# A change to a kernel

A Trainium2 kernel in Tile. Each change is traced through the code before it is run; then its result is given, and at the end why.

## The inputs

From the reference program:

~~~python
kernel_name = 'mk_cond_resid_d1_seqx_r2_bb4d94'
~~~

The reference program's inputs, by name, type and shape:

~~~text
x: float32 [64, 128, 512]
fside_16xSxS_0: float32 [16, 128, 128]
cond_64: float32 [64, 64]
mask_BxS_bk0: bool [64, 128]
L0_cond_g_in: float32 [512]
L0_cond_null_attn_bias: float32 [16]
L0_cond_Wq: float32 [512, 1024]
L0_cond_Wkv: float32 [512, 128]
L0_cond_Wo: float32 [1024, 512]
L0_cond_g_out: float32 [512]
~~~

## The kernel

This version passes the check below. Parts that the changes do not touch are left out, as marked.

~~~python
from contextlib import ExitStack
import concourse.bass as bass
import concourse.tile as tile
from concourse import mybir
from concourse.masks import make_identity
from concourse._compat import with_exitstack
FP = mybir.dt.float32
U8 = mybir.dt.uint8
AF = mybir.ActivationFunctionType
ALU = mybir.AluOpType
AX = mybir.AxisListType
PSUM = bass.MemoryType.PSUM
# ... lines 13 to 27 left out
):
    nc = tc.nc
    B, N, DIM = x.shape
    H = attn_bias.shape[0]
    DH = w_kv.shape[1] // 2
    P = 128
    KC = DIM // P
    NC = H // 2
    HC = NC // 2
    GB = 4
    NG = B // GB
    TOK = GB * N
    KVN = 2 * DH
    Q = 32
    NQ = P // Q
    NF = NC // 2
    R8 = 2 * NF
    NL = DH
    ROW = 1 + NL + N + 1
    LK, UK = slice(1, 1 + NL), slice(1 + NL, 1 + NL + N)
    assert NQ == GB and NQ == KC
# ... lines 49 to 52 left out
    assert N == P and DH == 64 and TOK == 512
    ctx.enter_context(tc.manual_schedule())
    const = ctx.enter_context(tc.tile_pool(name="const", bufs=1))
    ps_s = ctx.enter_context(tc.tile_pool(name="ps_s", bufs=1, space=PSUM))
    ps_q = ctx.enter_context(tc.tile_pool(name="ps_q", bufs=1, space=PSUM))
    ps_y = ctx.enter_context(tc.tile_pool(name="ps_y", bufs=1, space=PSUM))
    ps_two = ctx.enter_context(tc.tile_pool(name="ps_w", bufs=1, space=PSUM))
    class Turns:
        last = 1
        def tile(self, shape, dtype, tag, name, again=False):
            if not again:
                self.last = 1 - self.last
            return ps_two.tile(shape, dtype, tag=f"{tag}{self.last}", name=name)
    ps_w = Turns()
# ... lines 67 to 72 stand in the diff
        xs[m] = wM if m == XB else pool.tile([P, DIM], FP, tag=tag, name=f"x_{m}")
        if g < 2:
            queue.dma_start(out=xs[m], in_=x[m])
        else:
            nc.sync.dma_start(
                out=xs[m], in_=x[g * GB : (g + 1) * GB, t * Q : (t + 1) * Q, :]
            )
    def load_res(b):
        pool, tag = (rp, "res")
        if b >= B - 5:
            pool, tag = (gp, "xT") if b == B - 1 else (xp, "x")
        res[b] = pool.tile([P, DIM], FP, tag=tag, name=f"res_{b}")
        nc.sync.dma_start(out=res[b], in_=x[b])
    gp = ctx.enter_context(tc.tile_pool(name="gp", bufs=2))
    def load_mask(g):
        m8s[g] = gp.tile([P, TOK], U8, tag="m8", name=f"m8_{g}", bufs=1)
        nc.sync.dma_start(
            out=m8s[g],
            in_=mask[g * GB : (g + 1) * GB].rearrange("b n -> (b n)").partition_broadcast(P),
        )
# ... lines 93 to 115 left out
    for kc in (0, 3, 2, 1):
# ... lines 117 to 147 left out
        for rows, keys, base in (
            (slice(u * DH, (u + 1) * DH), LK, 0),
            (slice(u * DH, u * DH + Q), UK, N - Q),
            (slice(u * DH + Q, (u + 1) * DH), UK, N - 2 * Q),
        ):
# ... lines 153 to 191 left out
    small = ctx.enter_context(tc.tile_pool(name="small", bufs=4))
    dp = ctx.enter_context(tc.tile_pool(name="dp", bufs=2, space=bass.MemoryType.DRAM))
    xT, qT, vr = {}, {}, {}
# ... lines 195 to 256 left out
    def norm_T(m):
        g, t = divmod(m, GB)
        if t == 0:
            xT[g] = gp.tile([P, GB, KC, N], FP, tag="xT", name=f"xT_{g}")
        xh = xs.pop(m)
        pt = ps_w.tile([P, KC, P], FP, tag="w", name=f"pxT_{m}")
        for kc in range(KC):
            nc.tensor.transpose(pt[:, kc, :], xh[:, kc * P : (kc + 1) * P], ident)
        for at, to, n in ((0, 0, 2), (3, 2, 1), (2, 3, 1)):
            nc.scalar.copy(
                xT[g][:, t, :, to * Q : (to + n) * Q], pt[:, :, at * Q : (at + n) * Q]
            )
    xbs = {}
    def tokens_T(m):
        g, t = divmod(m, GB)
        if t == 0:
            xbs[g] = hp.tile([P, NQ, KC, NQ, Q], FP, tag="xb", name=f"xb_{g}", bufs=1)
        nc.vector.transpose(
            xbs[g][:, :, :, PLACE[t], :].rearrange("p j c q -> p c j q"),
            xs.pop(m).rearrange("p (c j k) -> p c j k", c=KC, k=Q),
        )
    xds = {}
    def tokens_out(g):
        xds[g] = dp.tile([P, NQ, KC * NQ * Q], FP, tag="xd", name=f"xd_{g}")
        nc.sync.dma_start(
            out=xds[g], in_=xbs.pop(g).rearrange("p j c t q -> p j (c t q)")
        )
# ... lines 284 to 294 stand in the diff
    def kv_pair(m, room=None):
        g, t = divmod(m, GB)
        if room is None:
            two = ps_s.tile([P, 2, DIM], FP, tag="s", name=f"pkv_{m}")
            pkv = two[:, 0, 0 : 2 * N]
        else:
# ... lines 301 to 312 stand in the diff
        nc.vector.tensor_scalar(nkv[K_ROWS], nkv[K_ROWS], -1.0, None, ALU.mult)
    def kv_pair_out(m, pkv):
        g, t = divmod(m, GB)
        if t == 0:
            vTs[g] = hp.tile([P, GB, N], FP, tag="kv", name=f"vT_{g}", bufs=1)
        two = slice(t, t + 2)
        nc.vector.tensor_scalar(
            vTs[g][V_ROWS, two],
            pkv[V_ROWS].rearrange("p (t n) -> p t n", t=2),
            nkv[V_ROWS],
            None,
            ALU.subtract,
        )
        src = pkv[K_ROWS].rearrange("p (t i q) -> p t i q", t=2, i=NQ)
        out = kT[K_ROWS, :, two].rearrange("p i t q -> p t i q")
        for at, to, n in ((0, 0, 2), (3, 2, 1), (2, 3, 1)):
            nc.scalar.activation(
                out[:, :, to : to + n],
                src[:, :, at : at + n],
# ... lines 332 to 338 stand in the diff
            vb[V_ROWS], vTs[g][V_ROWS].rearrange("p t (j q) -> p (t j) q", q=Q)
        )
        vd = dp.tile([Q, GB * NQ, DH], FP, tag="vd", name=f"vd_{g}")
        for at in range(0, DH, Q):
            nc.sync.dma_start(
# ... lines 344 to 354 stand in the diff
    wS = const.tile([P, 3, HK, HF], FP, name="wS")
    a11, a12 = wq[:, lo_k, 0:HF], wq[:, hi_k, 0:HF]
    a21, a22 = wq[:, lo_k, HF:], wq[:, hi_k, HF:]
    s1, s2, s4 = (wS[:, i] for i in range(3))
    s3 = a21
    xS, prod = {}, {}
    q_tags = {}
    def q_tiles(g, j, tags):
        for h, tag in enumerate(tags):
            qT[g, j, h] = gp.tile(
                [P, 2, GB // 2, 2, 2, DH], FP, tag=tag, name=f"qT_{g}_{j}_{h}", bufs=1
            )
            q_tags[g, j, h] = tag
    def q_next(g, h):
        q_tiles(g, h, [q_tags[g - 1, j, h] for j in range(2)])
    def q_part(g, c, h):
        f = c % NF
        return qT[g, f // 2, h][:, f % 2, :, :, c // NF, :]
    def q_whole(g, j, u, h):
        return qT[g, j, h][:, :, :, :, u, :]
    def q_room(c, h):
# ... lines 376 to 378 left out
        return ps_q.tile([P, 2, N], FP, tag="ac"[c % 2], name=f"pq_{c}_{h}")
    def q_mm(pq, c, h, t=slice(0, 2)):
        two = slice(2 * h + t.start, 2 * h + t.stop)
        for kc in (0, 3, 2, 1):
            nc.tensor.matmul(
                pq[:, t],
                wq[:, kc, c * P : (c + 1) * P],
                xT[0][:, two, kc, :],
                start=(kc == 0),
                stop=(kc == 1),
            )
    def q_copy(pq, c, h):
        nc.scalar.copy(
            q_part(0, c, h), pq.rearrange("p t (h i) -> p t h i", h=2)
        )
    def q_half(c, h):
        pq = q_room(c, h)
        q_mm(pq, c, h)
        q_copy(pq, c, h)
    def q_batches(cs):
        pqs = [q_room(c, 0) for c in cs]
        for t in range(2):
            for pq, c in zip(pqs, cs):
# ... lines 402 to 407 stand in the diff
            2: (s2, s1, a11, ALU.subtract),
            4: (s4, a12, s2, ALU.subtract),
            3: (s3, a11, a21, ALU.subtract),
        }[k]
        nc.vector.tensor_tensor(o, p, m, op)
    def token_sum(g, k):
        xS[g, k] = gp.tile([P, GB // 2, HK, N], FP, tag=f"xS{k}", name=f"xS{k}_{g}", bufs=1)
        lo, hi = xT[g][:, 0 : GB // 2], xT[g][:, GB // 2 :]
        b11, b12 = lo[:, :, lo_k], hi[:, :, lo_k]
        b21, b22 = lo[:, :, hi_k], hi[:, :, hi_k]
        p, m = {
            1: (b12, b11),
            2: (b22, xS.get((g, 1))),
# ... lines 421 to 439 stand in the diff
        t1, t2, t3, t4 = (xS.get((g, i)) for i in range(1, 5))
        return {
            1: (a11, lo[:, :, lo_k]),
            2: (a12, lo[:, :, hi_k]),
            3: (s4, hi[:, :, hi_k]),
            4: (a22, t4),
            5: (s1, t1),
            6: (s2, t2),
            7: (s3, t3),
        }[k]
    KEPT = {"p1": (0, 0), "u2": (0, 1), "u3": (HC, 0)}
    def keep(tag, g, f, name):
        u, h = KEPT[name]
        nc.scalar.copy(
            q_part(g, u + f, h), prod[tag].rearrange("p (t h i) -> p t h i", t=2, h=2)
        )
    def q_out(g, c, h, tag, name=None):
        o = q_part(g, c, h)
        p = prod[tag].rearrange("p (t h i) -> p t h i", t=2, h=2)
        if name is None:
            nc.scalar.copy(o, p)
        else:
            u, k = KEPT[name]
            nc.vector.tensor_tensor(o, p, q_part(g, u + c % NF, k), ALU.add)
    def product_two(g, j, k, pool, tag, start=True):
        if start:
            prod[tag] = pool.tile([P, 2, HT], FP, tag=tag, name=f"p{tag}_{g}_{j}_{k}")
        w, t = operands(g, k)
        for i in range(2):
# ... lines 469 to 481 stand in the diff
        nc.scalar.copy(
            q_whole(g, j, u // HC, h).rearrange("p f t h i -> p (f t h) i"),
            prod[tag].rearrange("p f (n i) -> p (f n) i", i=DH),
        )
    def q_out_two(g, j, u, h, tag, name):
        v, k = KEPT[name]
        nc.vector.tensor_tensor(
            q_whole(g, j, u, h).rearrange("p f t h i -> p (f t h) i"),
            prod[tag].rearrange("p f (n i) -> p (f n) i", i=DH),
            q_whole(g, j, v // HC, k).rearrange("p f t h i -> p (f t h) i"),
            ALU.add,
# ... lines 493 to 499 left out
    ROOMS = {
        2: (a12, wL[:, 0], wL[:, 1], wL[:, 2]),
# ... lines 502 to 504 left out
    inner_w, inner_x, inner = {}, {}, {}
    def weight_sums_inner(k, which=(1, 2, 4, 3), eng=nc.vector):
# ... lines 507 to 510 left out
        for i in which:
            o, p, m, op = {
                1: (r1, d21, d22, ALU.add),
                2: (r2, r1, d11, ALU.subtract),
                4: (r4, d12, r2, ALU.subtract),
                3: (r3, d11, d21, ALU.subtract),
            }[i]
            eng.tensor_tensor(o, p, m, op)
    def token_sums_inner(g, k):
        b = {
            2: xT[g][:, 0 : GB // 2, hi_k],
            3: xT[g][:, GB // 2 :, hi_k],
            4: xS.get((g, 4)),
        }[k]
        b11, b12, b21, b22 = b[:, 0, 0], b[:, 1, 0], b[:, 0, 1], b[:, 1, 1]
        n = 3 if k == 4 else 4
        x = gp.tile([P, n, N], FP, tag=f"xI{k}", name=f"xI{k}_{g}", bufs=1)
        if n == 4:
            t1, t3, t2, t4 = (x[:, i] for i in range(4))
            sums = ((x[:, 0:2], b[:, 1], b[:, :, 0]),)
        else:
            t1, t2, t4 = (x[:, i] for i in range(3))
            t3 = b12
# ... lines 534 to 540 stand in the diff
            inner[k] = ps_w.tile([P, 4, N], FP, "w", f"pi{k}_{g}_{h}", again=(k == 3))
        else:
            two = ps_s.tile([P, 2, 4, N], FP, tag="s", name=f"pi4_{g}_{h}")
            inner[k] = two[:, 0]
    def inner_products(k, g, h, which):
        for i in which:
            if k == 3 and i in (2, 3, 4):
                n = {2: 0, 3: 1, 4: 2}[i]
                to = prod["c"].rearrange("p f (t n) -> p (f t) n", t=2)[:, n]
# ... lines 550 to 562 stand in the diff
        u, hh = DEST[k]
        q = q_whole(g, h, u, hh)
        r = inner[k].rearrange("p a (h i) -> p a h i", h=2)
        four = q.rearrange("p f t h i -> p (f t) h i")
        o, p = {
# ... lines 568 to 574 left out
            "1*": (q[:, 1], r[:, A0 : A0 + 1].broadcast_to([P, 2, 2, DH])),
            "*1": (q[:, :, 1], r[:, A1 : A1 + 1].broadcast_to([P, 2, 2, DH])),
        }[part]
        nc.vector.tensor_tensor(o, p, o, ALU.add)
    S, nmax, rsum = {}, {}, {}
    def mask_neg(g):
        m8 = m8s.pop(g).rearrange("p (t j) -> p t j", t=GB)
        for keys, m in ((LK, m8[:, :, 0:NL]), (UK, m8)):
            nc.scalar.activation(
                mneg[:, :, keys], m, AF.Identity, bias=neg, scale=-NEG
            )
    def bias_add(b, parts=(slice(0, ROW),)):
        g, t = divmod(b, GB)
        if b < B - 1:
            S[b] = sp.tile([P, R8, ROW], FP, tag="s", name=f"s_{b}", bufs=3)
        else:
            S[b] = hp.tile([P, R8, ROW], FP, tag="xb", name=f"s_{b}", bufs=1)
        for keys in parts:
            nc.gpsimd.tensor_tensor(
                S[b][:, :, keys],
                biasp[:, :, keys],
                mneg[:, t, keys]
                .unsqueeze(1)
                .broadcast_to([P, R8, keys.stop - keys.start]),
                ALU.add,
# ... lines 600 to 623 stand in the diff
            pss[b, hf] = whole
        else:
            home = rooms(b, hf, tiles)
            pss[b, hf] = home
        for f in range(NF):
# ... lines 629 to 640 stand in the diff
        sv = S[b][:, :, KEYS[hf]].rearrange("p (r f) j -> p r f j", r=2)
# ... lines 642 to 648 stand in the diff
        if hf == 0:
            nmax[b] = small.tile([P, 2, R8], FP, tag="nmax", name=f"nmax_{b}")
        nc.vector.tensor_reduce(
            nmax[b][:, hf], S[b][:, :, WITH_NULL[hf]], AX.X, ALU.max, negate=True
        )
    def exps(b, hf, lo=0, hi=R8):
        if hf == 0 and lo == 0:
            rsum[b] = small.tile([P, 2, R8], FP, tag="rsum", name=f"rsum_{b}")
        for k in range(lo, hi):
            row = S[b][:, k, WITH_NULL[hf]]
            nc.scalar.activation(
                row,
                row,
                AF.Exp,
                bias=nmax[b][:, hf, k : k + 1],
                accum_out=rsum[b][:, hf, k : k + 1],
            )
    def exps_half(b, hf):
        exps(b, hf)
        rinv(b, hf)
        scale(b, hf)
    rinvs = {}
    def rinv(b, hf, lo=0, hi=R8):
        if lo == 0:
            rinvs[b, hf] = small.tile([P, R8], FP, tag="rinv", name=f"rinv_{b}_{hf}")
        nc.vector.reciprocal(rinvs[b, hf][:, lo:hi], rsum[b][:, hf, lo:hi])
    def scale(b, hf, lo=0, hi=R8):
        sv = S[b][:, lo:hi, KEYS[hf]]
        nc.gpsimd.tensor_tensor(
            sv,
            sv,
            rinvs[b, hf][:, lo:hi].unsqueeze(2).broadcast_to([P, hi - lo, sv.shape[2]]),
            ALU.mult,
        )
    oT, ys = {}, {}
    sbs = {}
    def blocks_T(b, lo=0, hi=R8):
        if lo == 0:
            sbs[b] = hp.tile([P, 6, R8, Q], FP, tag="sb", name=f"sb_{b}")
        nc.vector.transpose(
            sbs[b][:, :, lo:hi].rearrange("p j e q -> p e j q"),
            S[b][:, lo:hi, 1 : ROW - 1].rearrange("p e (j k) -> p e j k", k=Q),
        )
    pos = {}
# ... lines 693 to 707 stand in the diff
    def values_rooms_apart(p):
        shape = [P, 2, NF, Q]
        pos[p] = [
            pool.tile(shape, FP, tag=tag, name=f"po_{p}_{s}")
            for s, (pool, tag) in enumerate(
                ((ps_q, "c"), (ps_w, "w"), (ps_y, "Y"), (ps_w, "w"))
            )
        ]
        two = ps_s.tile([P, 2, DIM], FP, tag="s", name=f"po_{p + 1}_s")
        n = 2 * NF * Q
        inner = [
            two[:, i, 0:n].rearrange("p (s f q) -> p s f q", s=2, f=NF)
            for i in range(2)
        ]
        pos[p + 1] = [
            ps_q.tile(shape, FP, tag="a", name=f"po_{p + 1}_0"),
            inner[0],
# ... lines 725 to 731 stand in the diff
        turns = (
            ((0, 0, 2), (1, 1, 1), (2, 1, 1), (3, 1, 1)),
            ((0, 0, 2), (1, 0, 1), (1, 1, 1), (2, 1, 1)),
        )
# ... lines 736 to 746 stand in the diff
                        start=(turn == 0),
# ... lines 748 to 753 stand in the diff
        oT[p], oT[p + 1] = o[:, :, 0], o[:, :, 1]
        return o
    def add_null(to, src, by_vector):
        if by_vector:
            nc.vector.tensor_scalar(to, src, nv2, None, ALU.add)
        else:
            nc.scalar.activation(to, src, AF.Identity, bias=nv2)
    def values_out(p, po):
        o = result_room(p)
        for s in range(NQ):
            u, i = divmod(s, 2)
            to = o[:, u].rearrange("p b f (s q) -> p s (b f) q", q=Q)[
                :, i : 4 - i : 3 - 2 * i
            ]
            add_null(to, po[s].rearrange("p s b f q -> p s (b f) q"), False)
# ... lines 769 to 776 left out
    HE = DIM // 2
# ... lines 778 to 785 left out
    def out_weight_sum(k):
        p, m = ((e12, e11), (e22, sums_e[0]), (e22, e12), (e21, sums_e[1]))[k]
        nc.gpsimd.tensor_tensor(sums_e[k], p, m, ALU.subtract)
    def out_sum(p, k, eng=nc.gpsimd):
        h11, h12 = oT[p][:, 0], oT[p][:, 1]
        h21, h22 = oT[p + 1][:, 0], oT[p + 1][:, 1]
        if k == 0:
            yS[p] = bp.tile([P, HC, N], FP, tag="yS", name=f"yS_{p}", bufs=1)
        o, a, b, op = (
            (yS[p], h21, h22, ALU.add),
            (h11, yS[p], h11, ALU.subtract),
# ... lines 797 to 803 stand in the diff
            two = ps_s.tile([P, 2, DIM], FP, tag="s", name=f"py_{p}_{k}_s")
            prod[key] = two[:, 0, 0:HE]
        elif start:
            prod[key] = pool.tile([P, HE], FP, tag=tag, name=f"py{tag}_{p}_{k}")
        a, b = oT[p], oT[p + 1]
        h, w = {
# ... lines 810 to 812 left out
            4: (b[:, 1], sums_e[3]),
            5: (yS.get(p), sums_e[0]),
            6: (a[:, 0], sums_e[1]),
# ... lines 816 to 828 stand in the diff
        if b not in ys:
            if B - 6 <= b < B - 2:
                ys[b] = gp.tile(
                    [P, DIM], FP, tag=f"xS{b - B + 7}", name=f"y_{b}", bufs=1
                )
            elif b == B - 1:
                ys[b] = gp.tile([P, DIM], FP, tag="xT", name=f"y_{b}")
            else:
                ys[b] = hp.tile([P, DIM], FP, tag="y", name=f"y_{b}", bufs=3)
        return ys[b][:, lo_e if e == 0 else hi_e]
    def out_keep(p, tag, name):
        i, e = Y_KEPT[name]
        o = y_half(p + i, e)
        if name == "yu2":
            nc.vector.tensor_copy(o, prod["y" + tag])
        else:
            nc.scalar.copy(o, prod["y" + tag])
    def out_part(b, e, tag, add=True):
# ... lines 847 to 875 left out
    def pair_residual(b):
        nc.vector.tensor_tensor(ys[b], yn.pop(b), res.pop(b), ALU.add)
# ... lines 878 to 880 left out
    def weights_q(kc, half):
        w = wq[:, kc, firsts[half]]
        if kc not in SCALED[half]:
            nc.vector.tensor_scalar(w, w, gin8[:, kc : kc + 1], None, ALU.mult)
        else:
            nc.scalar.activation(w, w, AF.Copy, scale=gin8[:, kc : kc + 1])
# ... lines 887 to 890 left out
    PAIRS = B // 2
    late_T = []
    def turn(d):
        a, b, p = 2 * d, 2 * d + 1, 2 * d - 2
        g = d // 2 + 1
# ... lines 896 to 901 stand in the diff
        scores(b, 1, ((ps_y, "X"), (ps_q, "c")))
        scores_add(a, 0)
        scores_add(b, 0)
        scores_max(a, 0)
# ... lines 906 to 913 stand in the diff
        if d % 2 == 0:
# ... lines 915 to 951 stand in the diff
        if d == PAIRS:
            blocks_T(*late_T.pop())
            late_nmr(p - 3)
# ... lines 955 to 959 left out
            for m in (p, p + 1):
                values(m)
                values_out_one(m)
            return
        scores(a, 0, ((ps_y, "Y"), (ps_w, "w")))
        scores(b, 0, ((ps_q, "a"), (ps_w, "w")))
        scores(a, 1)
        scores_add(a, 0)
        scores_add(b, 0)
        scores_max(a, 0)
        scores_add(a, 1)
        values_rooms(p, ((ps_q, "c"), (ps_w, "w"), (ps_y, "X"), (ps_w, "w")))
        values(p)
        values(p + 1)
        scores(b, 1, ((ps_y, "Y"), (ps_q, "a")))
        if d + 1 < PAIRS:
            bias_add(a + 2)
        exps(a, 0, 0, 4)
        result_room(p)
        values_out_one(p, (0, 1))
        scores_max(b, 0)
        values_out_one(p + 1)
        values_out_one(p, (2, 3))
        out_sum(p, 0, nc.vector)
# ... lines 984 to 993 stand in the diff
            product(g, f, 1, *rooms_a[f])
            keep(rooms_a[f][1], g, f, "p1")
        kv_pair_out(g * GB, pkv)
        norm_apply(m)
        for f in range(2):
            product(g, f, 2, ps_w, "w")
            q_out(g, f, 0, "w", "p1")
        tokens_T(m)
        for f in range(2):
            product(g, f, 5, *rooms_c[f])
        for f in range(2):
            product(g, f, 6, *rooms_a[f], start=False)
            keep(rooms_a[f][1], g, f, "u2")
        norm_apply(m + 1)
        for f in range(2):
            product(g, f, 7, *rooms_a[f], start=False)
            keep(rooms_a[f][1], g, f, "u3")
            q_out(g, HC + f, 1, rooms_c[f][1], "u3")
        tokens_T(m + 1)
        load_x(m + 2)
        load_x(m + 3)
        blocks_T(1)
        for f in range(2):
            product(g, f, 4, *rooms_a[f], start=False)
            q_out(g, HC + f, 0, rooms_a[f][1])
        for f in range(2):
            product(g, f, 3, *rooms_c[f], start=False)
            q_out(g, f, 1, rooms_c[f][1], "u2")
# ... lines 1022 to 1038 left out
    def late_gain(b, eng=nc.vector):
# ... lines 1040 to 1043 left out
    def body_end(d):
        a, b, p, l = 2 * d, 2 * d + 1, 2 * d - 2, 2 * d - 4
        last = d + 1 == PAIRS
        lo, hi = (0, R8 // 2), (R8 // 2, R8)
# ... lines 1048 to 1180 left out
    def body(d):
# ... lines 1182 to 1185 left out
        sums = h == 0
# ... lines 1187 to 1189 left out
        pkv = kv_pair(g * GB + 2 * h)
# ... lines 1191 to 1309 left out
        q_out(g, HC + f1, 1, "c", "u3")
        bias_add(b + 2)
        out_product(p, 3, ps_y, "Y", start=False)
        out_part(p, 1, "Y")
        product(g, f1, 3, ps_q, "c", start=False)
        q_out(g, f1, 1, "c", "u2")
        out_product(p, 7, ps_y, "X", start=False)
        out_part(p + 1, 1, "X")
        blocks_T(b)
        product(g, f1, 4, ps_q, "a", start=False)
# ... lines 1320 to 1323 left out
        out_product(p, 4, ps_y, "X", start=False)
        out_part(p + 1, 0, "X", False)
    def body_full(d):
        a, b, p, l = 2 * d, 2 * d + 1, 2 * d - 2, 2 * d - 4
        g, h = d // 2 + 1, d % 2
# ... lines 1329 to 1353 stand in the diff
        pair_gain(l)
        pair_residual(l)
        store(l)
        out_sum(p, 0)
        if sums:
            token_sum(g, 4)
        out_product(p, 1, ps_y, "X")
# ... lines 1361 to 1372 stand in the diff
        out_part(p, 0, "w")
        out_sum(p, 3)
        if xw:
# ... lines 1376 to 1379 left out
        rinv(b, 0)
        if xw:
# ... lines 1382 to 1384 left out
                tokens_in(g + 1)
        for r in (p, p + 1):
            load_res(r)
        if m + 2 < B and xw:
# ... lines 1389 to 1394 stand in the diff
        inner_out(2, g, h, "11")
        inner_out(2, g, h, "00,11")
        if sums:
            token_sums_inner(g, 3)
            token_sums_inner(g, 4)
        inner_room(3, g, h)
# ... lines 1401 to 1412 stand in the diff
        inner_out(2, g, h, "01,10")
        inner_room(4, g, h)
        inner_products(4, g, h, (1,))
        inner_out(4, g, h, "00")
        exps(b, 1, 0, 3)
        if h == 1:
            values_T(g)
        out_product(p, 6, ps_y, "X", start=False)
# ... lines 1421 to 1446 stand in the diff
        inner_out(4, g, h, "01,10")
        if d == PAIRS - 3:
            pair_stats(p)
            pair_pow(p)
        blocks_T(b)
        out_product(p, 4, ps_y, "X", start=False)
        out_part(p + 1, 0, "X", False)
    def gains_T():
        pg = ps_y.tile([P, KC], FP, tag="X", name="pg")
        nc.tensor.transpose(pg, gin_rows, ident[0:KC, 0:KC])
        nc.vector.tensor_scalar(gin8, pg, DH**-0.5, None, ALU.mult)
        nc.vector.tensor_copy(gin, pg)
    def keep_busy(k):
        pb = ps_s.tile([P, P], FP, tag="s", name="busy")
        for _ in range(k):
# ... lines 1462 to 1488 left out
    pkv = kv_pair(0)
    for kc in (0, 3, 1):
# ... lines 1491 to 1498 left out
    kv_pair_out(0, pkv)
# ... lines 1500 to 1502 left out
    kv_pair_out(2, pkv2)
    load_mask(0)
# ... lines 1505 to 1511 left out
    null_shift(1)
    causal(0)
    q_batches((5,))
# ... lines 1515 to 1525 stand in the diff
    load_x(9)
    load_late()
    bias_add(1)
    scores(0, 0, ((ps_y, "Y"), (ps_w, "w")))
    scores(0, 1)
    scores_add(0, 0)
    scores_max(0, 0)
    scores_add(0, 1)
# ... lines 1534 to 1546 stand in the diff
    scores_max(1, 0)
# ... lines 1548 to 1597 stand in the diff
    "cond_64",
    "mask_BxS_bk0",
    "L0_cond_g_in",
# ... lines 1601 to 1607 left out
def kernel(**inputs):
# ... lines 1609 to 1614 left out
    arrays, args = {}, []
    for name in _INS:
        a = _np.ascontiguousarray(inputs[name])
        arrays[f"in_{name}_dram"] = a
        args.append(nc.dram_tensor(f"in_{name}_dram", a.shape, _mybir.dt.from_np(a.dtype), kind="ExternalInput").ap())
    for i, (shape, dtype) in enumerate(_OUTS):
        dt = _mybir.dt.from_np(_np.dtype(dtype))
        args.append(nc.dram_tensor(f"out_{i}_dram", shape, dt, kind="ExternalOutput").ap())
# ... lines 1623 to 1627 left out
~~~

## The check

Each version is built for the chip and then run in the instruction-level simulator with its race detector on. The run must end, and the outputs must be finite and agree with the reference within bounds. A version can fail by a data race, a semaphore race, a deadlock, NaN or inf, wrong values, a read of memory that it has not written, or a refusal by the build. The simulator fills memory that was never written with NaN and refuses most reads of bytes that still belong to an earlier tile. Tile gives a tile its slot at its first write; tiles of one tag take their slots in the order in which the code first writes them, while other ready work may be reordered; a deadlock over slots is found when the kernel is built.

## Change 1, to the kernel above

~~~diff
--- before.py
+++ after.py
@@ -67,6 +67,23 @@
     xp = ctx.enter_context(tc.tile_pool(name="xp", bufs=XB))
     rp = ctx.enter_context(tc.tile_pool(name="rp", bufs=2))
     xs, res, m8s = {}, {}, {}
+    mms, wishes, done = [], [], {}
+    def matmul(*args, free=False, **kw):
+        mms.append([nc.tensor.matmul(*args, **kw).ins, free])
+    def ahead(*keys):
+        for key in keys:
+            wishes.extend((len(mms), i) for i in done.get(key, ()))
+    def waits_ahead():
+        sync = mybir.DependencyInfo(
+            mybir.DependencyClass.Sync, mybir.DependencyReason.DATA
+        )
+        for n, producer in wishes:
+            while not mms[n - 1][1]:
+                n -= 1
+            mms[n - 1][1] = False
+            tc.add_manual_dep(
+                mms[n - 1][0], producer.name, sync, reason="a later matmul's operand"
+            )
     def load_x(m, queue=nc.sync):
         g, t = divmod(m, GB)
         pool, tag = (rp, "res") if m in (XB + 1, XB + 2) else (xp, "x")
@@ -284,11 +301,13 @@
     def tokens_in(g):
         xT[g] = gp.tile([P, GB, KC, N], FP, tag="xT", name=f"xT_{g}")
         xd = xds.pop(g).rearrange("(i p) j e -> j p i e", p=Q)
+        done["t", g] = []
         for j in range(NQ):
-            nc.sync.dma_start(
+            move = nc.sync.dma_start(
                 out=xT[g][j * Q : (j + 1) * Q].rearrange("p i c n -> p i (c n)"),
                 in_=xd[j],
             )
+            done["t", g].append(move.ins)
     K_ROWS, V_ROWS = slice(0, DH), slice(DH, P)
     kT = hp.tile([P, NQ, GB, Q], FP, tag="kT", name="kT", bufs=1)
     vTs = {}
@@ -301,12 +320,13 @@
             pool, tag = room
             pkv = pool.tile([P, 2 * N], FP, tag=tag, name=f"pkv_{m}")
         for kc in range(KC):
-            nc.tensor.matmul(
+            matmul(
                 pkv,
                 wkv[:, kc, :],
                 xT[g][:, t : t + 2, kc, :],
                 start=(kc == 0),
                 stop=(kc == KC - 1),
+                free=kc > 0,
             )
         return pkv
     def null_negative():
@@ -332,7 +352,9 @@
                 AF.Identity,
                 bias=nkv[K_ROWS],
             )
-        nc.sync.dma_start(out=kT[V_ROWS, :, two], in_=kT[K_ROWS, :, two])
+        done["k", m // 2] = [
+            nc.sync.dma_start(out=kT[V_ROWS, :, two], in_=kT[K_ROWS, :, two]).ins
+        ]
     def values_T(g):
         vb = hp.tile([P, GB * NQ, Q], FP, tag="vb", name=f"vb_{g}", bufs=1)
         nc.vector.transpose(
@@ -344,11 +366,13 @@
                 out=vd[:, :, at : at + Q], in_=vb[DH + at : DH + at + Q]
             )
         vr[g] = hp.tile([P, GB, NQ, DH], FP, tag="vr", name=f"vr_{g}")
+        done["v", g] = []
         for s in range(NQ):
-            nc.sync.dma_start(
+            move = nc.sync.dma_start(
                 out=vr[g][s * Q : (s + 1) * Q].rearrange("p t j d -> p (t j) d"),
                 in_=vd,
             )
+            done["v", g].append(move.ins)
     HK, HT, HF = KC // 2, TOK // 2, H * DH // 2
     lo_k, hi_k = slice(0, HK), slice(HK, KC)
     lo_t, hi_t = slice(0, HT), slice(HT, TOK)
@@ -402,6 +426,57 @@
                 q_mm(pq, c, 0, slice(t, t + 1))
         for pq, c in zip(pqs, cs):
             q_copy(pq, c, 0)
+    def pair_sums():
+        lo, hi = xT[0][:, 2], xT[0][:, 3]
+        b11, b12, b21, b22 = lo[:, lo_k], hi[:, lo_k], lo[:, hi_k], hi[:, hi_k]
+        t1, t2, t3, t4 = (
+            gp.tile([P, 2, HK, N], FP, tag=tag, name=f"xP_{tag}", bufs=1)[:, i]
+            for tag in ("xI2", "xI3")
+            for i in range(2)
+        )
+        for o, p, m in (
+            (t1, b12, b11),
+            (t2, b22, t1),
+            (t3, b22, b12),
+            (t4, b21, t2),
+        ):
+            nc.gpsimd.tensor_tensor(o, p, m, ALU.subtract)
+        pair_x.update({1: b11, 2: b21, 3: b22, 4: t4, 5: t1, 6: t2, 7: t3})
+    pair_x = {}
+    def pair_product(k, pool, tag, start=True):
+        if start:
+            prod["p" + tag] = pool.tile([P, NF, N], FP, tag=tag, name=f"pp{k}")
+        w = {1: a11, 2: a12, 3: s4, 4: a22, 5: s1, 6: s2, 7: s3}[k]
+        for f in range(NF):
+            for kc in range(HK):
+                first = start and f == 0 and kc == 0
+                nc.tensor.matmul(
+                    prod["p" + tag][:, f],
+                    w[:, kc, f * P : (f + 1) * P],
+                    pair_x[k][:, kc],
+                    start=first,
+                    stop=(kc == HK - 1),
+                    skip_group_check=not (start and f == 0),
+                )
+    PAIR_KEPT = {"p1": (0, 0), "u2": (0, 1), "u3": (1, 0)}
+    def pair_place(j, u, t):
+        return qT[0, j, 1][:, :, t, :, u, :]
+    def pair_source(tag, j):
+        return prod["p" + tag][:, 2 * j : 2 * j + 2].rearrange(
+            "p f (i d) -> p f i d", d=DH
+        )
+    def pair_keep(tag, name=None):
+        u, t = PAIR_KEPT[name] if name else (1, 0)
+        for j in range(2):
+            nc.scalar.copy(pair_place(j, u, t), pair_source(tag, j))
+    def pair_out(u, t, tag, name):
+        for j in range(2):
+            nc.vector.tensor_tensor(
+                pair_place(j, u, t),
+                pair_source(tag, j),
+                pair_place(j, *PAIR_KEPT[name]),
+                ALU.add,
+            )
     def weight_sum(k):
         o, p, m, op = {
             1: (s1, a21, a22, ALU.add),
@@ -421,19 +496,20 @@
             3: (b22, b12),
             4: (b21, xS.get((g, 2))),
         }[k]
-        nc.gpsimd.tensor_tensor(xS[g, k], p, m, ALU.subtract)
+        done["x", g, k] = [nc.gpsimd.tensor_tensor(xS[g, k], p, m, ALU.subtract).ins]
     def product(g, f, k, pool, tag, start=True):
         if start:
             prod[tag] = pool.tile([P, HT], FP, tag=tag, name=f"p{tag}_{g}_{f}_{k}")
         w, t = operands(g, k)
         for kc in range(HK):
-            nc.tensor.matmul(
+            matmul(
                 prod[tag],
                 w[:, kc, f * P : (f + 1) * P],
                 t[:, :, kc, :],
                 start=(start and kc == 0),
                 stop=(kc == HK - 1),
                 skip_group_check=not start,
+                free=kc > 0,
             )
     def operands(g, k):
         lo, hi = xT[g][:, 0 : GB // 2], xT[g][:, GB // 2 :]
@@ -469,13 +545,14 @@
             f = 2 * j + i
             for kc in range(HK):
                 first = start and i == 0 and kc == 0
-                nc.tensor.matmul(
+                matmul(
                     prod[tag][:, i],
                     w[:, kc, f * P : (f + 1) * P],
                     t[:, :, kc, :],
                     start=first,
                     stop=(kc == HK - 1),
                     skip_group_check=not (start and i == 0),
+                    free=i + kc > 0,
                 )
     def keep_two(tag, g, j, name):
         u, h = KEPT[name]
@@ -534,7 +611,8 @@
             sums = (t1, b12, b11), (t3, b22, b12)
         inner_x[k, g] = {1: b11, 2: b21, 3: b22, 4: t4, 5: t1, 6: t2, 7: t3}
         for o, p, m in (*sums, (t2, b22, t1), (t4, b21, t2)):
-            nc.gpsimd.tensor_tensor(o, p, m, ALU.subtract)
+            last = nc.gpsimd.tensor_tensor(o, p, m, ALU.subtract)
+        done["inner", g, k] = [last.ins]
     A2, A1, A0 = range(3)
     def inner_room(k, g, h):
         if k < 4:
@@ -550,13 +628,14 @@
             else:
                 at = {1: A0, 2: A2, 3: A1, 4: A0, 5: A1, 6: A0, 7: A0}[i]
                 to = inner[k][:, at]
-            nc.tensor.matmul(
+            matmul(
                 to,
                 inner_w[k][i][:, h],
                 inner_x[k, g][i],
                 start=(i == 1),
                 stop=True,
                 skip_group_check=(i != 1),
+                free=False,
             )
     DEST = {2: (0, 0), 3: (0, 1), 4: (1, 0)}
     def inner_out(k, g, h, part):
@@ -600,24 +679,16 @@
             )
     KEYS = LK, UK
     WITH_NULL = slice(0, 1 + NL), slice(1 + NL, ROW)
-    def lower_rooms(a):
-        two = [
-            pool.tile([P, 2, NF, NL], FP, tag=tag, name=f"sc_{a}_0_{tag}")
-            for pool, tag in ((ps_y, "Y"), (ps_w, "w"))
-        ]
-        return [[t[:, i] for t in two] for i in range(2)]
     def rooms(b, hf, tiles):
         nk = N if hf == 1 else NL
         return [
             pool.tile([P, NF, nk], FP, tag=tag, name=f"sc_{b}_{hf}_{tag}")
             for pool, tag in tiles
         ]
-    def scores(b, hf, tiles=None, home=None):
+    def scores(b, hf, tiles=None):
         g, t = divmod(b, GB)
         nk = N if hf == 1 else NL
-        if home is not None:
-            pss[b, hf] = home
-        elif tiles is None:
+        if tiles is None:
             whole = ps_s.tile([P, 2, NF * nk], FP, tag="s", name=f"ps_{b}_{hf}")
             whole = whole.rearrange("p r (f j) -> p r f j", f=NF)
             home = [whole[:, r] for r in range(2)]
@@ -629,12 +700,13 @@
             for r in range(2):
                 rows = slice(r * DH, (r + 1) * DH)
                 for u in range(2):
-                    nc.tensor.matmul(
+                    matmul(
                         home[r][u * DH : (u + 1) * DH, f, :],
                         qT[g, f // 2, t // 2][rows, f % 2, t % 2, hf, u],
                         kT[rows, 0 : nk // Q, t, :],
                         start=True,
                         stop=True,
+                        free=f % 2 == 1,
                     )
     pss = {}
     def scores_add(b, hf):
@@ -642,7 +714,8 @@
         pv = pss.pop((b, hf))
         if isinstance(pv, list):
             for r in (1, 0):
-                nc.vector.tensor_tensor(sv[:, r], pv[r], sv[:, r], ALU.add)
+                last = nc.vector.tensor_tensor(sv[:, r], pv[r], sv[:, r], ALU.add)
+            done["s", b, hf] = [last.ins]
         else:
             nc.vector.tensor_tensor(sv, pv, sv, ALU.add)
     def scores_max(b, hf):
@@ -693,15 +766,10 @@
     def values_rooms(
         p, rooms=((ps_q, "a"), (ps_w, "w"), (ps_y, "Y"), (ps_w, "w"))
     ):
-        po = []
-        for s, (pool, tag) in enumerate(rooms):
-            if pool is ps_s:
-                two = ps_s.tile([P, 2, 2, 2, NF, Q], FP, tag="s", name=f"po_{p}_s")
-                po.append(two[:, 0])
-            else:
-                po.append(
-                    pool.tile([P, 2, 2, NF, Q], FP, tag=tag, name=f"po_{p}_{s}")
-                )
+        po = [
+            pool.tile([P, 2, 2, NF, Q], FP, tag=tag, name=f"po_{p}_{s}")
+            for s, (pool, tag) in enumerate(rooms)
+        ]
         pos[p] = [t[:, :, 0] for t in po]
         pos[p + 1] = [t[:, :, 1] for t in po]
         return po
@@ -725,7 +793,8 @@
             inner[1],
             ps_y.tile(shape, FP, tag="X", name=f"po_{p + 1}_3"),
         ]
-    def values(b):
+    WIDE = (1, 3)
+    def values(b, wide=()):
         g, t = divmod(b, GB)
         sb = sbs.pop(b)
         po = pos[b]
@@ -736,11 +805,15 @@
         for turn in range(len(turns[0])):
             for s in range(NQ):
                 j, to, n = turns[s % 2][turn]
+                if s in wide and j == 1:
+                    if turn == 2:
+                        continue
+                    n = 2
                 quad = slice(s * Q, (s + 1) * Q)
                 slots = slice(2 * to + j, 2 * to + j + 2 * n - 1, 2)
                 for r in range(2):
                     rows = slice(r * DH, (r + 1) * DH)
-                    nc.tensor.matmul(
+                    matmul(
                         po[s][rows, to : to + n],
                         vr[g][quad, t, PLACE[j], :],
                         sb[quad, slots, r * NF : (r + 1) * NF, :],
@@ -748,6 +821,7 @@
                         stop=True,
                         skip_group_check=(turn > 0),
                         tile_position=(s * Q, r * DH),
+                        free=turn > 0,
                     )
     def result_room(p):
         o = bp.tile([P, 2, 2, NF, N], FP, tag="oT", name=f"oT_{p}", bufs=1)
@@ -797,7 +871,7 @@
             (h21, h22, h11, ALU.subtract),
             (h12, h12, h11, ALU.subtract),
         )[k]
-        eng.tensor_tensor(o, a, b, op)
+        done["y", p, k] = [eng.tensor_tensor(o, a, b, op).ins]
     def out_product(p, k, pool, tag, start=True):
         key = "y" + tag
         if start and pool is ps_s:
@@ -816,13 +890,14 @@
             7: (b[:, 0], sums_e[2]),
         }[k]
         for c in range(HC):
-            nc.tensor.matmul(
+            matmul(
                 prod[key],
                 h[:, c, :],
                 w[:, c, :],
                 start=(start and c == 0),
                 stop=(c == HC - 1),
                 skip_group_check=not start,
+                free=c > 0,
             )
     Y_KEPT = {"yp1": (0, 0), "yu2": (0, 1), "yp5": (1, 1)}
     def y_half(b, e):
@@ -896,6 +971,9 @@
         homes = (ps_y, "Y"), (ps_q, "a")
         if d == 1:
             homes = homes[::-1]
+        steady = 3 < d < PAIRS - 2
+        if steady:
+            ahead(("k", d), ("v", d // 2) if d % 2 else None)
         scores(a, 0, (homes[0], (ps_w, "w")))
         scores(b, 0, (homes[1], (ps_w, "w")))
         scores(a, 1)
@@ -906,8 +984,11 @@
         scores_add(a, 1)
         scores_add(b, 1)
         po = values_rooms(p)
-        values(p)
-        values(p + 1)
+        if steady:
+            ahead(("s", b, 0))
+        more = d == 4 or (d % 2 and d > 14)
+        values(p, WIDE[0 if more else 1 :] if steady else ())
+        values(p + 1, WIDE[1:] if steady else ())
         if d % 2 and (d + 1) // 2 < NG:
             mask_neg((d + 1) // 2)
         bias_add(a + 2)
@@ -915,37 +996,6 @@
             token_sum(g, 1)
             token_sum(g, 2)
         exps(a, 0)
-        values_out(p, po)
-    def turn_full(d):
-        a, b, p = 2 * d, 2 * d + 1, 2 * d - 2
-        g, h = d // 2 + 1, d % 2
-        home = lower_rooms(a)
-        scores(a, 0, home=home[0])
-        scores(b, 0, home=home[1])
-        scores(a, 1)
-        scores(b, 1, ((ps_y, "X"), (ps_q, "c")))
-        scores_add(a, 0)
-        scores_add(b, 0)
-        scores_max(a, 0)
-        scores_add(a, 1)
-        scores_add(b, 1)
-        q_next(g, h)
-        product_two(g, h, 1, ps_q, "a")
-        po = values_rooms(p, ((ps_y, "Y"), (ps_w, "w"), (ps_s, "s"), (ps_w, "w")))
-        values(p)
-        values(p + 1)
-        if h and g < NG:
-            mask_neg(g)
-        bias_add(a + 2)
-        if d == 4:
-            token_sum(g, 1)
-            token_sum(g, 2)
-        exps(a, 0)
-        keep_two("a", g, h, "p1")
-        scores_max(b, 0)
-        rinv(a, 0)
-        scale(a, 0)
-        exps(b, 0, 0, 3)
         values_out(p, po)
     def turn_end(d):
         a, b, p = 2 * d, 2 * d + 1, 2 * d - 2
@@ -984,10 +1034,9 @@
         exps(a, 0, 4)
         rinv(a, 0)
         scores_add(b, 1)
-    def body_first():
+    def body_first(pkv):
         g, m = 1, 2 * GB
         q_next(g, 0)
-        pkv = kv_pair(g * GB)
         rooms_a = ((ps_q, "a"), (ps_y, "X"))
         rooms_c = ((ps_q, "c"), (ps_y, "Y"))
         for f in range(2):
@@ -1329,25 +1378,31 @@
         xw = g + 1 < NG
         m = (g + 1) * GB + 2 * h
         sums = h == 0
+        q_next(g, h)
+        if sums:
+            ahead(("t", g))
+        pkv = kv_pair(g * GB + 2 * h)
+        scores_max(b, 0)
+        rinv(a, 0)
+        scale(a, 0)
         on = two_stats((ys[l], ys[l + 1]), "o")
         if sums:
             token_sums_inner(g, 2)
             token_sum(g, 3)
-        pkv = kv_pair(g * GB + 2 * h, (ps_q, "c"))
+        kv_pair_out(g * GB + 2 * h, pkv)
+        if h == 1 and xw:
+            load_mask(g + 1)
         nmrs[l], nmrs[l + 1] = two_nmr(*on, "o")
         if xw:
             xn = two_stats((xs[m], xs[m + 1]), "x")
-        kv_pair_out(g * GB + 2 * h, pkv)
-        if h == 1 and xw:
-            load_mask(g + 1)
-        product_two(g, h, 6, ps_q, "a", start=False)
+        scores_max(a, 1)
+        product_two(g, h, 1, ps_q, "a")
+        keep_two("a", g, h, "p1")
         pair_norm(l)
-        scores_max(a, 1)
-        keep_two("a", g, h, "u2")
         inner_room(2, g, h)
         inner_products(2, g, h, (1,))
         inner_out(2, g, h, "00")
-        exps(b, 0, 3, 4)
+        exps(b, 0, 0, 1)
         scores_max(b, 1)
         if xw:
             xnmr[m], xnmr[m + 1] = two_nmr(*xn, "x")
@@ -1361,12 +1416,19 @@
         out_keep(p, "X", "yp1")
         out_sum(p, 1)
         out_sum(p, 2)
+        exps(b, 0, 1, 4)
+        if sums:
+            ahead(("x", g, 2))
+        product_two(g, h, 6, ps_q, "a", start=False)
         pair_norm(l + 1, (ps_y, "Y"))
+        keep_two("a", g, h, "u2")
         if xw:
             norm_apply(m)
         product_two(g, h, 5, ps_q, "c")
         exps(b, 0, 4)
         pair_gain(l + 1)
+        if sums:
+            ahead(("inner", g, 2))
         inner_products(2, g, h, (6,))
         inner_out(2, g, h, "01")
         out_product(p, 2, ps_w, "w")
@@ -1389,6 +1451,8 @@
             load_x(m + 2)
             load_x(m + 3)
         exps(a, 1, 0, 4)
+        if sums:
+            ahead(("x", g, 3))
         product_two(g, h, 7, ps_q, "a", start=False)
         keep_two("a", g, h, "u3")
         inner_products(2, g, h, (7, 5, 2))
@@ -1401,12 +1465,15 @@
         inner_products(3, g, h, (1,))
         q_out_two(g, h, 1, 1, "c", "u3")
         inner_out(3, g, h, "00")
+        ahead(("y", p, 0))
         out_product(p, 5, ps_y, "Y")
         exps(a, 1, 4)
         rinv(a, 1)
         scale(a, 1)
         scale(b, 0)
         out_keep(p, "Y", "yp5")
+        if sums:
+            ahead(("inner", g, 3))
         inner_products(3, g, h, (6, 5))
         inner_out(3, g, h, "01")
         inner_products(2, g, h, (4, 3))
@@ -1421,26 +1488,27 @@
         out_keep(p, "X", "yu2")
         inner_products(3, g, h, (7,))
         exps(b, 1, 3)
+        blocks_T(a)
         rinv(b, 1)
-        blocks_T(a)
         scale(b, 1)
         bias_add(b + 2)
-        if h and xw:
-            token_sum(g + 1, 1)
-            token_sum(g + 1, 2)
         if d == PAIRS - 3:
             bias_add(B - 1)
+        if sums:
+            ahead(("inner", g, 4))
         inner_products(4, g, h, (6,))
         inner_out(4, g, h, "01")
         inner_out(3, g, h, "1*")
         inner_out(3, g, h, "*1")
         inner_products(3, g, h, (2, 3, 4))
+        ahead(("y", p, 2))
         out_product(p, 7, ps_y, "X", start=False)
         out_part(p + 1, 1, "X")
         inner_products(4, g, h, (7, 5, 2))
         inner_out(4, g, h, "11")
         inner_out(4, g, h, "00,11")
         q_out_two(g, h, 0, 1, "c", "u2")
+        ahead(("y", p, 3))
         out_product(p, 3, ps_y, "Y", start=False)
         out_part(p, 1, "Y")
         inner_products(4, g, h, (4, 3))
@@ -1515,11 +1583,14 @@
     norm_apply(7)
     norm_T(5)
     mask_neg(0)
+    weight_sum(1)
     q_batches((6,))
     norm_T(6)
     null_shift(0)
+    pair_sums()
     bias_add(0, (slice(0, UK.start), slice(UK.start, ROW)))
     q_half(7, 0)
+    weight_sum(2)
     norm_T(7)
     load_null_value()
     load_x(8)
@@ -1534,13 +1605,15 @@
     scores_max(0, 1)
     bias_add(2)
     exps(0, 0, 0, 4)
-    q_half(0, 1)
+    pair_product(1, ps_q, "a")
+    pair_keep("a", "p1")
     exps(0, 0, 4)
-    q_half(1, 1)
+    pair_product(2, ps_w, "w")
     rinv(0, 0)
     scale(0, 0)
     token_sum(1, 1)
     token_sum(1, 2)
+    weight_sum(3)
     scores(1, 0, ((ps_y, "X"), (ps_w, "w")))
     scores(1, 1)
     scores_add(1, 0)
@@ -1548,50 +1621,50 @@
     scores_add(1, 1)
     scores_max(1, 1)
     exps(0, 1, 0, 4)
-    q_half(2, 1)
+    pair_product(6, ps_q, "a", start=False)
+    pair_keep("a", "u2")
     exps(0, 1, 4)
     rinv(0, 1)
     scale(0, 1)
-    weight_sum(1)
-    weight_sum(2)
+    pair_out(0, 0, "w", "p1")
     weight_sum(4)
-    q_half(3, 1)
+    pair_product(5, ps_q, "c")
     exps(1, 0, 0, 4)
-    q_half(4, 1)
+    pair_product(7, ps_q, "a", start=False)
+    pair_keep("a", "u3")
     exps(1, 0, 4)
     rinv(1, 0)
     norm_stats(8)
     norm_stats(9)
     scale(1, 0)
-    q_half(5, 1)
+    pkv = kv_pair(GB)
+    pair_out(1, 1, "c", "u3")
+    pair_product(4, ps_q, "a", start=False)
     blocks_T(0)
     norm_nmr(8)
     norm_nmr(9)
     exps(1, 1, 0, 4)
-    q_half(6, 1)
+    pair_keep("a")
+    pair_product(3, ps_q, "c", start=False)
+    pair_out(0, 1, "c", "u2")
     exps(1, 1, 4)
     rinv(1, 1)
     token_sum(1, 3)
     token_sum(1, 4)
     scale(1, 1)
-    q_half(7, 1)
-    weight_sum(3)
     bias_add(3)
     for k in range(4):
         out_weight_sum(k)
-    body_first()
+    body_first(pkv)
     for d in range(1, PAIRS - 2):
-        if d > 3:
-            turn_full(d)
-            body_full(d)
-        else:
-            turn(d)
-            body(d)
+        turn(d)
+        (body_full if d > 3 else body)(d)
     for d in range(PAIRS - 2, PAIRS):
         turn_end(d)
         body_end(d)
     turn_end(PAIRS)
     body_last()
+    waits_ahead()
 _INS = [
     "x",
     "fside_16xSxS_0",
~~~

### Trace

1. The hunks, in order.
- Helpers `matmul`, `ahead`, `waits_ahead`: record matmuls and add Sync edges from an earlier `free` matmul to a producer.
- `tokens_in`, `kv_pair_out`, `values_T`, `token_sum`, `token_sums_inner`, `scores_add`, `out_sum`: record producers in `done`.
- `kv_pair`, `product`, `product_two`, `inner_products`, `scores`, `values`, `out_product`: go through `matmul` with a `free` flag.
- New `pair_*`: Strassen form of q for batches 2 and 3. SBUF tags "xI2", "xI3"; PSUM tags "a", "c", "w".
- `lower_rooms`, `home=`, the `ps_s` branch of `values_rooms` and `turn_full` are removed.
- `values` gains `wide`; `turn` gains `ahead` calls.
- `body_first` takes `pkv`, issued earlier on tag "s".
- `body_full` takes over work from `turn_full`; `kv_pair` moves to tag "s"; the `token_sum(g + 1, 1/2)` calls go.
- Prologue: `q_half(c, 1)` gives way to `pair_*`; `weight_sum(1,2,3)` move earlier.

2. Does `weight_sum(3)` destroy weights still needed? `s3 = a21` and the sum writes `a11 - a21` in place. The raw `a21` is read by `weight_sum(1)` and by `q_mm` for c ≥ 4 (kc 0, columns from `HF`). In the printed lines the last such readers are `weight_sum(1)` and `q_half(7, 0)`, both before `weight_sum(3)`; the `q_half(c, 1)` calls are gone. `pair_product` takes a11, a12, a22, s1..s4 only. `s2` is written before product 6, `s4` before product 3. Whether `weights_q` has scaled everything before the earlier `weight_sum(1)` lies in left-out lines 1462 to 1511; `q_batches((5,))` already reads all four kc before it.

3. `pair_sums`. The generator runs tag outer, i inner: t1, t2 are two separate tiles of tag "xI2", t3, t4 two separate tiles of tag "xI3", each tag with `bufs=1`. The `gp.tile(...)` call sits in the element expression, so it is evaluated once per (tag, i): four tiles in all. `[:, i]` picks half 0 of the first tile and half 1 of the second.

4. Slots for "xI2". Tile A (t1) is first written by `(t1, b12, b11)` and takes the one slot. Tile B (t2) is first written by `(t2, b22, t1)`, which reads t1, that is tile A. B needs the slot, the slot is released only after all accessors of A, and this instruction is an accessor of A. A is also read later by `pair_product(5, ...)`. The instruction would wait on its own completion: a deadlock over slots, found at the build, if the four calls give four tiles.

5. Test of step 3 against the syntax. The expression is `(gp.tile(...)[:, i] for tag in (...) for i in range(2))`. Both loops follow the element, and no intermediate binding holds the tile across i. Each evaluation calls `gp.tile` anew, with the same name `xP_{tag}` twice. The shape `[P, 2, HK, N]` suggests one tile per tag was meant, but the printed code makes two. A repeated name is also used by the passing code (`pq_{c}_{h}` is distinct per call; `"busy"` repeats if `keep_busy` is called more than once, which is left out). Whether the builder merges or refuses equal names, the Trainium skill does not say; the printed lines give two tiles with one slot.

6. Slots for "xI3". Tile C (t3) is written by `(t3, b22, b12)` and read by `pair_product(7, ...)`. Tile D (t4) is written by `(t4, b21, t2)` and must wait for C's release, so for product 7. On the GpSimd queue, under `tc.manual_schedule()`, `bias_add(0, ...)` follows `pair_sums()`; `scores_add(0, 0)` needs S[0], and PSUM tag "w" for `pair_product(2)` depends on the score adds. `pair_product(7)` comes after all of these on TensorE. In program order this is a second cycle, independent of step 4.

7. Size of the tags. `[P, 2, 2, 128]` fp32 is 2 KiB per partition, equal to the existing `[P, 4, N]` of "xI2" and "xI3". No growth.

8. `pair_product` accumulation. NF = 4 (16 heads, NC = 8), tile `[P, 4, 128]` fp32 = one bank. `start` is set only for f = 0, kc = 0; it clears the bits of the whole bank, f = 1..3 then overwrite at kc = 0 and add at kc = 1. The Trainium skill, "PSUM — Partial Sum Buffer", names this idiom for groups with disjoint columns. Tag "a" runs 1, 6, 7, 4 with no other start on that bank between them in the printed lines; tag "c" runs 5, 3. The destinations match `KEPT`: p1 at (0,0), u2 at (0,1), u3 at (1,0); `pair_out(1, 1, "c", "u3")` precedes the final `pair_keep("a")` that overwrites (1,0). `pair_out(0, 0, "w", "p1")` stands after `scores(1, 0, (..., (ps_w, "w")))`, which takes the other turn of "w", so the product-2 bank is intact.

9. `xT[0][:, 3]` is read by `pair_sums`; for group 0 it is written by `norm_T(3)`, in left-out lines before `kv_pair_out(2, pkv2)`, which already needs batches 2 and 3.

10. Early `kv_pair(GB)` on tag "s", `bufs=1`: it follows `scores_add(1, 1)`, which releases the tile; the next "s" user comes after `kv_pair_out(g * GB, pkv)` in `body_first`. In `body_full` it follows `scores_add(a, 1)` in `turn`. No cycle here.

11. Wide `values`. Odd s uses ((0,0,2),(1,0,1),(1,1,1),(2,1,1)). With wide, turn 1 has j = 1, to = 0, n = 2: slots `slice(1, 4, 2)` = 1, 3; turn 2 had slot 2·1+1 = 3 into position 1. The merge is exact and turn 2 is skipped. Turn 3 has j = 2 and is untouched.

12. `ahead`. `done.get(None, ())` is empty. Each wish walks back to a free matmul. For `("k", d)`: key `m // 2` with m = 2d, written in the body before, early in it, well before the last `out_product(p, 4, ...)` matmuls that receive the edge. For `("y", p, 3)`, `out_sum(p, 3)` is also far earlier. For `("s", b, 0)` the free matmuls are in `scores(b, 1)`, f = 1 or 3; the add depends on `scores(b, 0)`, earlier on TensorE. The edges only add order, so no race arises from them.

13. Removed work. `turn` calls `token_sum(g, 1/2)` for even d, replacing the deleted calls; `mask_neg` is in `turn`. Exps for (b, 0) cover 0–1, 1–4, 4–8 after `scores_max(b, 0)`; `q_next`, product 1 and `keep_two(..., "p1")` reappear before `inner_out(2, g, h, "00")`.

14. Weighing. The arithmetic and the added edges close. The open fault is steps 3 to 6: two tiles on a one-slot tag, where the first write of the second reads the first. That holds on every schedule and is met at the build, before any simulation. The forecast is a deadlock over the "xI2" slot; the remaining doubt is how the builder treats the repeated tile name.

Verdict before the run: it deadlocks (chance of passing: 7 in 100).

### Result

The version deadlocked.

~~~text
DeadlockException: Deadlock detected!
Tile xP_xI2_459 (needed by I-463, InstTensorTensor from kernel.py::443) is waiting for a slot of tag 'xI2' of pool 'gp' (bufs=1); all of that tag's slots are held by xP_xI2_458.
Tile sc_1_0_w_577 (needed by I-580, InstMatmult from kernel.py::72) is waiting for a slot of tag 'w1' of pool 'ps_w' (bufs=1); all of that tag's slots are held by sc_0_0_w_497.
If the tiles on a line above must be live at the same time, raise bufs= for their tag or give some of them another tag.
  line 1696, in kernel: with _tile.TileContext(nc) as tc:
~~~

## Trying a fix

Steps 3 and 4 found it. `xP_xI2_458` is the tile behind `t1` and `xP_xI2_459` the one behind `t2`; I-463 is the subtraction that writes `t2` from `t1`. One tile per tag, split into halves, is needed, also for "xI3".

~~~diff
--- before.py
+++ after.py
@@ -431,6 +431,9 @@
         b11, b12, b21, b22 = lo[:, lo_k], hi[:, lo_k], lo[:, hi_k], hi[:, hi_k]
         t1, t2, t3, t4 = (
-            gp.tile([P, 2, HK, N], FP, tag=tag, name=f"xP_{tag}", bufs=1)[:, i]
-            for tag in ("xI2", "xI3")
+            both[:, i]
+            for both in [
+                gp.tile([P, 2, HK, N], FP, tag=tag, name=f"xP_{tag}", bufs=1)
+                for tag in ("xI2", "xI3")
+            ]
             for i in range(2)
         )
~~~

Each tag now has one tile whose halves hold two sums, so no write waits for a sibling's release. The `w1` wait should go too: `bias_add(0, ...)` follows `pair_sums()` on GpSimd, and `scores_add(0, 0)`, which releases `sc_0_0_w_497`, needs its output. Sizes stay equal to the existing 2 KiB tiles. The remaining risk is a second fault hidden so far, in the edges of `waits_ahead`, in the values of `pair_product`, or at a left-out user of these tags. Chance of passing: 86 in 100.

The patched version passed the check.

The run confirms the cause for "xI2" and that the `w1` wait goes with it; the patched version was not run on a chip. The patch cures the fault for the check: each tag has one tile, and `bufs` and the sums are unchanged. It takes back no part of the change. One tile per tag is one cure and not the only possible one, as "is needed" above suggests: the message itself also offers more `bufs` or another tag. The "xI3" half was mended in the same hunk, so no run shows alone that it was needed.

## Why change 1 failed

The deciding rule, which the message shows: tiles of one tag that are live together need as many slots as there are tiles. A write that takes a slot cannot also read the tile whose release it waits for. Before the change, `q_half(c, 1)` made these q values without any such sums, and `token_sums_inner` makes one tile `x` per call and takes its parts as `x[:, i]`.

On a chip. The build stops while the instructions are being ordered, so no program exists and nothing reaches a chip.

The trace in hindsight. Step 4 decided it, on the count of four tiles in step 3. The forecast holds, but three details are false. Step 6 says that tag "w" for `pair_product(2)` depends on the score adds; `Turns` gives that tile the other turn than `scores(0, 0)`, and it is `scores(1, 0)` that waits for a score add. Its conclusion stands, since `pair_product(7)` follows `scores(1, 0)` on TensorE. Step 12 puts the producer of `("k", d)` in the body before; `body_full(d)` writes key d + 2, so the producer lies two bodies back, which only helps. Step 2 gives `a21` as kc 0; `lo_k` covers kc 0 and 1, and the readers are the same. The doubt of steps 5 and 14 is settled: the build gave tiles of equal name separate numbers. The message does not report the second cycle of step 6, on "xI3". Steps 2 and 9 rested on left-out lines, step 12 partly on the left-out lines of `body`, and step 5 guessed at repeated `keep_busy` calls. The pass of the patched version covers steps 2, 9 and 12 for the check; it does not show how often `keep_busy` is called.

To carry over. Where a change allocates tiles inside a loop, comprehension or generator, count how often `pool.tile` is evaluated per tag, and compare the number of those tiles that are live together with `bufs`; a tile whose first write reads another tile of the same one-slot tag deadlocks the build.
